# A change to a kernel

A Trainium2 kernel in Tile for eight cores. Each change is traced through the code before it is run; then its result is given, and at the end why.

## The inputs

From the reference program:

~~~python
kernel_name = 'mk_xattn_seq_d2_seqx_r8_cdd753'
~~~

The reference program's inputs, by name, type and shape, before any split over the cores:

~~~text
x: bfloat16 [8, 128, 256]
ctx_2048: bfloat16 [8, 128, 256]
L0_xattn_ln1_w: bfloat16 [256]
L0_xattn_ln1_b: bfloat16 [256]
L0_xattn_ln2_w: bfloat16 [256]
L0_xattn_ln2_b: bfloat16 [256]
L0_xattn_maa_x: bfloat16 [256]
L0_xattn_maa_w1: bfloat16 [256, 160]
L0_xattn_maa_w2: bfloat16 [5, 32, 256]
L0_xattn_maa_stack: bfloat16 [5, 256]
L0_xattn_time_decay: bfloat16 [256]
L0_xattn_decay_w1: bfloat16 [256, 64]
L0_xattn_decay_w2: bfloat16 [64, 256]
L0_xattn_faaaa: bfloat16 [32, 8]
L0_xattn_Wr: bfloat16 [256, 256]
L0_xattn_Wk: bfloat16 [256, 256]
L0_xattn_Wv: bfloat16 [256, 256]
L0_xattn_Wg: bfloat16 [256, 256]
L0_xattn_Wo: bfloat16 [256, 256]
L0_xattn_gn_w: bfloat16 [256]
L0_xattn_gn_b: bfloat16 [256]
L0_xattn_ffn_maa_k: bfloat16 [256]
L0_xattn_ffn_maa_r: bfloat16 [256]
L0_xattn_ffn_Wk: bfloat16 [256, 256]
L0_xattn_ffn_Wr: bfloat16 [256, 256]
L0_xattn_ffn_Wv: bfloat16 [256, 256]
L1_xattn_Wqkv0: bfloat16 [3072, 128]
L1_xattn_Wqkv1: bfloat16 [3072, 128]
L1_xattn_Winj0: bfloat16 [3072, 128]
L1_xattn_Winj1: bfloat16 [3072, 128]
L1_xattn_Wo: bfloat16 [128, 1024]
L1_xattn_bo: bfloat16 [128]
L1_xattn_r_w_bias: bfloat16 [16, 64]
~~~

## The kernel

This version passes the check below. Lines that stand in the diff are not repeated here, as marked.

~~~python
from concourse import mybir
import concourse.bass as bass
from concourse.masks import make_identity
AF = mybir.ActivationFunctionType
ALU = mybir.AluOpType
AX = mybir.AxisListType
BF = mybir.dt.bfloat16
FH = mybir.dt.float16
F32 = mybir.dt.float32
ET = mybir.EngineType
def input_shard_spec():
    c = ("core_a", "core_b", "hbm")
    return {"x": (c, None, None), "ctx_2048": (c, None, None)}
def kernel(tc, ins, outs):
    with tc.sbuf_pool(name="sb", bufs=1) as sb, tc.psum_pool(name="ps", bufs=1) as ps:
        with tc.manual_schedule(engines={ET.PE, ET.Activation, ET.DVE, ET.Pool, ET.SP}):
            _body(tc, ins, outs, sb, ps)
def _body(tc, ins, outs, sb, ps):
    nc = tc.nc
    ins = {k: v[tuple(slice(None) for _ in v.shape)] for k, v in ins.items()}
    P0 = "L0_xattn_"
    P1 = "L1_xattn_"
# ... lines 23 to 29 stand in the diff
    def mms(lst, start=True, stop=True):
        n = len(lst)
        for i, (o, l, r) in enumerate(lst):
            mm(o, l, r, start and i == 0, stop and i == n - 1)
    def v2(ap):
        return ap.rearrange("p (a t) -> p a t", a=2)
    xin = ins["x"][0]
    ctx = ins["ctx_2048"][0]
    def load_vec(eng, name, src, n):
        t = T([128, n], BF, name)
        with nc.allow_non_contiguous_dma(reason="small vector"):
            eng.dma_start(out=t[:], in_=src.rearrange("(a p) -> p a", p=128))
        return t
    def load_T(name, src):
        r, c = src.shape
# ... lines 45 to 51 stand in the diff
    SP.dma_start(out=x[:], in_=xin)
    mw1 = T([128, 2, 160], BF, "mw1")
# ... lines 54 to 80 stand in the diff
    WvT = load_T("WvT", ins[P0 + "Wv"])
# ... lines 82 to 87 stand in the diff
    tdec = load_vec(G, "tdec", ins[P0 + "time_decay"], 2)
    s0 = T([128, 2, 8], BF, "s0")
# ... lines 90 to 166 stand in the diff
    mms([(pw[:, 0:128], dw1[:, e, :], cur[e]) for e in range(2)], stop=False)
    def feat(pf, WT, src, start, stop):
        mms([(pf[:, o * 128:(o + 1) * 128], WT[:, e, o * 128:(o + 1) * 128], src[e]) for o in range(2) for e in range(2)], start, stop)
    xm = {}
    def pm_mm(f, b):
        pm = bank(b, f"pm{f}")
        l = []
        for e in range(2):
            o = pm[:, e * 128:(e + 1) * 128]
            if f < 4:
                l.append((o, w2A[:, f, e * 128:(e + 1) * 128], xA[:]))
            l.append((o, w2B[:, f, e * 128:(e + 1) * 128], xB[:]))
        mms(l)
        return pm
    def xm_tt(f, pm):
# ... lines 182 to 217 stand in the diff
        mms([(pv[:, d * 128:(d + 1) * 128], sel[:, dh * 4 + d, :], vT[:, Ti, :]) for d in range(4)])
        return pv
    pv0 = vexp(0, 0)
    pm3 = pm_mm(3, 2)
    prT = bank(7, "prT")
    feat(prT, WrT, cur, True, False)
    pv1 = vexp(1, 3)
    V.tensor_tensor(ae[0][:, 0:4, 1:128], pv0[:].rearrange("p (d t) -> p d t", d=4)[:, :, 0:127],
                    kT[:, 0:1, 0:127].to_broadcast([128, 4, 127]), ALU.mult)
    xm_tt(3, pm3)
    ve = {}
    def ve_copy(c, pv):
        ve[c] = T([128, 4, 128], BF, f"ve{c}")
        A.copy(ve[c][:], pv[:].rearrange("p (d t) -> p d t", d=4))
    def ae_tt(eng, c):
        Ti, dh = c // 2, c % 2
# ... lines 234 to 247 stand in the diff
    def scan(c):
        Ti, dh = c // 2, c % 2
        S[c] = T([128, 4, 128], BF, f"S{c}")
        V.tensor_tensor_scan(S[c][:].rearrange("p a b -> p (a b)"), wext[Ti][:].rearrange("p a b -> p (a b)"),
                             ae[Ti][:, dh * 4:dh * 4 + 4, :].rearrange("p a b -> p (a b)"), 0.0, ALU.mult, ALU.add)
# ... lines 253 to 336 stand in the diff
    rwf = T([128, 8], F32, "rwf")
# ... lines 338 to 392 stand in the diff
        l = []
        for w in range(2):
# ... lines 395 to 414 stand in the diff
    attn = T([128, 8, 2, 128], FH, "attn")
    attT = T([128, 8, 256], FH, "attT")
    def qk_z(p):
        l = []
        for w in range(2):
# ... lines 420 to 436 stand in the diff
            for par in range(2):
                r0 = par * 64
                mm(s1b[p][par][:, it * 256:(it + 1) * 256], qT[p][r0:r0 + 64, it * 128:(it + 1) * 128], kT1[p][r0:r0 + 64, :], it == 0, it == 1)
    def maxes(p):
# ... lines 441 to 454 stand in the diff
                mm(s2b[p][par][:, jt * 256:(jt + 1) * 256], kT1[p][r0:r0 + 64, jt * 128:(jt + 1) * 128], qT[p][r0:r0 + 64, :], jt == 0)
        for par in range(2):
            r0 = par * 64
            mm(v2(s2b[p][par][:]), hot[r0:r0 + 64, :],
               mT[p][r0:r0 + 64].rearrange("p a b -> p (a b)")[:, None, :].to_broadcast([64, 2, 256]), stop=True)
    def exps(p):
        for par in range(2):
# ... lines 462 to 468 stand in the diff
            for it in range(2):
                o = (it * 2 + par) * 65
                for jt in range(2):
                    mm(po[p][:, o:o + 65], Pt[h][:, jt, it * 128:(it + 1) * 128], v1[:, jt, h, :], n == 0, n == 7)
                    n += 1
    def norm(p):
        ov = po[p][:, 0:260].rearrange("p (g d) -> p g d", d=65)
# ... lines 476 to 535 stand in the diff
            V.tensor_scalar(yh[:, it, :], py[:, it * 128:(it + 1) * 128], mv3[:, it, 0:1], rs3[:, it:it + 1], ALU.subtract, ALU.mult)
            PE.transpose(pyt[:, it, :], yh[:, it, :], idh[:])
        V.tensor_copy(mine[:].rearrange("p (a b) -> p a b", a=2), pyt[:])
        cc.remote_dma_broadcast_einops(every[:], mine[:], remote_sem=recv, repeat="R p f -> S p R f")
        cc.wait_inc(recv, 16, acquire=[every[:]])
    SP.dma_start(out=outs[0][:].rearrange("b p l -> p b l"), in_=every[:])
~~~

## The check

Each version is built for the chip and then run in the instruction-level simulator with its race detector on. The run must end, and the outputs must be finite and agree with the reference within bounds. A version can fail by a data race, a semaphore race, a deadlock, NaN or inf, wrong values, a read of memory that it has not written, or a refusal by the build. The simulator fills memory that was never written with NaN and refuses most reads of bytes that still belong to an earlier tile. Tile gives a tile its slot at its first write; tiles of one tag take their slots in the order in which the code first writes them, while other ready work may be reordered; a deadlock over slots is found when the kernel is built.

## Change 1, to the kernel above

~~~diff
--- before.py
+++ after.py
@@ -23,7 +23,8 @@
     V, A, G, PE, SP = nc.vector, nc.scalar, nc.gpsimd, nc.tensor, nc.sync
     def T(shape, dt, name):
         return sb.tile(shape, dt, name=name)
-    def bank(i, name, shape=(128, 512), dt=F32):
+    def bank(i, name, shape=None, dt=F32):
+        shape = shape or ((128, 260) if i == 4 else (128, 512))
         return ps.tile(list(shape), dt, name=name, tag=f"b{i}")
     def mm(o, l, r, start=False, stop=False):
         PE.matmul(o, l, r, start=start, stop=stop, skip_group_check=True)
@@ -45,7 +46,12 @@
         t = T([128, c // 128, r], BF, name)
         SP.dma_start_transpose(t[:], src)
         return t
-    A.preload_act_table(AF.Sqrt)
+    dmy = T([128, 512], BF, "dmy")
+    V.memset(dmy[:], 0.0)
+    def fill(t, n, cols=512):
+        for _ in range(n):
+            mm(t[:, 0:cols], dmy[:, 0:128], dmy[:, 0:cols], True, True)
+    A.preload_act_table(AF.Abs_reciprocal_sqrt)
     idf = T([128, 128], F32, "idf")
     make_identity(nc, idf[:])
     x = T([128, 256], BF, "x")
@@ -54,27 +60,37 @@
     A.dma_start(out=mw1[:], in_=ins[P0 + "maa_w1"].rearrange("(a p) c -> p a c", p=128))
     ln1w = load_vec(SP, "ln1w", ins[P0 + "ln1_w"], 2)
     ln1b = load_vec(A, "ln1b", ins[P0 + "ln1_b"], 2)
-    mx_x = load_vec(A, "mx_x", ins[P0 + "maa_x"], 2)
+    mx_x = load_vec(G, "mx_x", ins[P0 + "maa_x"], 2)
+    prev1 = load_vec(G, "prev1", ctx[1], 2)
     w2f = T([128, 256], BF, "w2f")
-    A.dma_start(out=w2f[:], in_=ins[P0 + "maa_w2"][0:4].flatten_outer_dims())
-    prev1 = load_vec(G, "prev1", ctx[1], 2)
+    G.dma_start(out=w2f[:], in_=ins[P0 + "maa_w2"][0:4].flatten_outer_dims())
     eps = T([128, 1], F32, "eps")
     V.memset(eps[:], 1e-5)
+    xB = T([128, 128], FH, "xB")
+    V.memset(xB[:], 0.0)
+    V.memset(xB[32:33, :], 1.0)
+    hsel = T([128, 16], BF, "hsel")
+    with nc.allow_low_precision(reason="exact 0/1"):
+        V.tensor_reduce(hsel[:], idf[:].rearrange("p (h d) -> p h d", d=8), AX.X, ALU.add)
+    blk = T([128, 128], BF, "blk")
+    V.tensor_copy(blk[:].rearrange("p (h d) -> p h d", d=8), hsel[:, :, None].to_broadcast([128, 16, 8]))
+    idb = T([128, 128], BF, "idb")
+    V.tensor_copy(idb[:], idf[:])
+    idh = T([128, 128], FH, "idh")
+    V.tensor_copy(idh[:], idf[:])
     w2B = T([128, 5, 256], BF, "w2B")
     V.memset(w2B[:], 0.0)
-    A.dma_start(out=w2B[0:32, 4, :], in_=ins[P0 + "maa_w2"][4])
-    A.dma_start(out=w2B[32:33, :, :], in_=ins[P0 + "maa_stack"].rearrange("(o f) e -> o f e", o=1))
+    msk = T([128, 4], F32, "msk")
+    V.tensor_reduce(msk[:], idf[:].rearrange("p (f c) -> p f c", f=4), AX.X, ALU.add)
+    R = T([128, 1032], BF, "R")
+    A.activation(R[:, 0:1024].rearrange("p (d m) -> p d m", d=8), blk[:, None, :].to_broadcast([128, 8, 128]), AF.Copy, scale=-0.125)
+    sel = T([128, 8, 128], BF, "sel")
+    A.activation(sel[:].rearrange("p d (h k) -> p d h k", k=8),
+                 idb[:].rearrange("p (h d) -> p d h", d=8)[:, :, :, None].to_broadcast([128, 8, 16, 8]), AF.Copy)
     dw1 = T([128, 2, 128], BF, "dw1")
     V.memset(dw1[:, :, 64:128], 0.0)
     dw2 = T([128, 256], BF, "dw2")
     V.memset(dw2[64:128, :], 0.0)
-    xB = T([128, 128], FH, "xB")
-    V.memset(xB[:], 0.0)
-    V.memset(xB[32:33, :], 1.0)
-    mB = T([128, 2, 256], FH, "mB")
-    mA = T([128, 2, 256], FH, "mA")
-    V.memset(mA[:, :, 160:256], 0.0)
-    V.memset(mB[:, :, 160:256], 0.0)
     wext = [T([128, 4, 128], F32, f"wext{i}") for i in range(2)]
     for i in range(2):
         V.memset(wext[i][:, :, 0:1], 0.0)
@@ -82,6 +98,8 @@
     WkT = load_T("WkT", ins[P0 + "Wk"])
     WrT = load_T("WrT", ins[P0 + "Wr"])
     WgT = load_T("WgT", ins[P0 + "Wg"])
+    G.dma_start(out=w2B[0:32, 4, :], in_=ins[P0 + "maa_w2"][4])
+    G.dma_start(out=w2B[32:33, :, :], in_=ins[P0 + "maa_stack"].rearrange("(o f) e -> o f e", o=1))
     with nc.allow_non_contiguous_dma(reason="small rows"):
         G.dma_start(out=dw1[:, :, 0:64], in_=ins[P0 + "decay_w1"].rearrange("(a p) c -> p a c", p=128))
     G.dma_start(out=dw2[0:64, :], in_=ins[P0 + "decay_w2"])
@@ -90,77 +108,61 @@
     with nc.allow_non_contiguous_dma(reason="state"):
         G.dma_start(out=s0[:], in_=ctx[2:10, :].flatten().rearrange("(T p d) -> p T d", p=128, d=8))
     uvec = load_vec(G, "uvec", ins[P0 + "faaaa"].flatten(), 2)
-    gnw = T([128, 256], BF, "gnw")
-    G.dma_start(out=gnw[:], in_=ins[P0 + "gn_w"].rearrange("(o f) -> o f", o=1).to_broadcast([128, 256]))
-    gnb = T([128, 256], BF, "gnb")
-    G.dma_start(out=gnb[:], in_=ins[P0 + "gn_b"].rearrange("(o f) -> o f", o=1).to_broadcast([128, 256]))
+    gnw = load_vec(G, "gnw", ins[P0 + "gn_w"], 2)
+    gnb = load_vec(G, "gnb", ins[P0 + "gn_b"], 2)
     WoT = load_T("WoT", ins[P0 + "Wo"])
     FkT = load_T("FkT", ins[P0 + "ffn_Wk"])
+    fmk = load_vec(SP, "fmk", ins[P0 + "ffn_maa_k"], 2)
     FrT = load_T("FrT", ins[P0 + "ffn_Wr"])
+    fmr = load_vec(SP, "fmr", ins[P0 + "ffn_maa_r"], 2)
+    u = T([128, 256], BF, "u")
+    SP.dma_start(out=u[:], in_=ctx)
     FvT = load_T("FvT", ins[P0 + "ffn_Wv"])
-    fmk = load_vec(SP, "fmk", ins[P0 + "ffn_maa_k"], 2)
-    fmr = load_vec(SP, "fmr", ins[P0 + "ffn_maa_r"], 2)
     ln2w = load_vec(SP, "ln2w", ins[P0 + "ln2_w"], 2)
     ln2b = load_vec(SP, "ln2b", ins[P0 + "ln2_b"], 2)
     prev0 = load_vec(SP, "prev0", ctx[0], 2)
-    u = T([128, 256], BF, "u")
-    SP.dma_start(out=u[:], in_=ctx)
     rwb = load_vec(SP, "rwb", ins[P1 + "r_w_bias"].flatten(), 8)
     bo = load_vec(SP, "bo", ins[P1 + "bo"], 1)
     Wi = [load_T(f"Wi{c}", ins[P1 + f"Winj{c}"]) for c in range(2)]
     Wq = [load_T(f"Wq{c}", ins[P1 + f"Wqkv{c}"]) for c in range(2)]
     W1oT = load_T("W1oT", ins[P1 + "Wo"])
-    idb = T([128, 128], BF, "idb")
-    V.tensor_copy(idb[:], idf[:])
-    idh = T([128, 128], FH, "idh")
-    V.tensor_copy(idh[:], idf[:])
-    msk = T([128, 4], F32, "msk")
-    V.tensor_reduce(msk[:], idf[:].rearrange("p (f c) -> p f c", f=4), AX.X, ALU.add)
-    hsel = T([128, 16], BF, "hsel")
-    with nc.allow_low_precision(reason="exact 0/1"):
-        V.tensor_reduce(hsel[:], idf[:].rearrange("p (h d) -> p h d", d=8), AX.X, ALU.add)
-    blk = T([128, 128], BF, "blk")
-    V.tensor_copy(blk[:].rearrange("p (h d) -> p h d", d=8), hsel[:, :, None].to_broadcast([128, 16, 8]))
+    pt = bank(0, "pt")
+    fill(pt, 7)
     st = T([128, 6], F32, "st")
     mv = T([128, 2], F32, "mv")
-    sd = T([128, 1], F32, "sd")
     rs = T([128, 1], F32, "rs")
+    V.tensor_scalar(R[:].rearrange("p (d r) -> p d r", r=129)[:, :, 0:128].rearrange("p d (h e) -> p d h e", e=8)[:, :, :, 0],
+                    hsel[:, None, :].to_broadcast([128, 8, 16]), 0.875, None, ALU.mult)
     V.bn_stats(st[:], x[:])
     V.bn_aggr(mv[:], st[:])
-    A.activation(sd[:], mv[:, 1:2], AF.Sqrt, bias=eps[:])
-    A.preload_act_table(AF.Exp)
-    lnw = T([128, 2], F32, "lnw")
-    V.tensor_copy(lnw[:], ln1w[:])
-    mxf = T([128, 2, 2], F32, "mxf")
-    V.tensor_copy(mxf[:, 0, :], mx_x[:])
-    V.tensor_scalar(mxf[:, 1, :], mx_x[:], -1.0, 1.0, ALU.mult, ALU.add)
-    V.reciprocal(rs[:], sd[:])
+    A.activation(rs[:], mv[:, 1:2], AF.Abs_reciprocal_sqrt, bias=eps[:])
+    bc = T([128, 128], BF, "bc")
+    V.scalar_tensor_tensor(bc[:], blk[:], -0.125, idb[:], ALU.mult, ALU.add)
     xh = T([128, 256], FH, "xh")
     V.tensor_scalar(xh[:], x[:], mv[:, 0:1], rs[:], ALU.subtract, ALU.mult)
+    mxf = T([128, 2], F32, "mxf")
+    V.tensor_copy(mxf[:], mx_x[:])
     xe = T([128, 2, 130], FH, "xe")
     V.tensor_copy(xe[:, :, 1], prev1[:])
-    w2A = T([128, 4, 256], BF, "w2A")
+    mB = T([128, 2, 160], FH, "mB")
     for e in range(2):
-        A.activation(mB[:, e, 0:160], mw1[:, e, :], AF.Copy, scale=mxf[:, 0, e:e + 1])
-    pt = bank(0, "pt")
+        A.activation(mB[:, e, :], mw1[:, e, :], AF.Copy, scale=mxf[:, e:e + 1])
+    A.preload_act_table(AF.Exp)
     mms([(pt[:, e * 128:(e + 1) * 128], xh[:, e * 128:(e + 1) * 128], idh[:]) for e in range(2)])
-    V.tensor_scalar(xe[:, 1, 2:130], pt[:, 128:256], ln1w[:, 1:2], ln1b[:, 1:2], ALU.mult, ALU.add)
-    A.activation(xe[:, 0, 2:130], pt[:, 0:128], AF.Identity, bias=ln1b[:, 0:1], scale=lnw[:, 0:1])
-    V.tensor_tensor(mA[:, :, 0:160], mw1[:], mB[:, :, 0:160], ALU.subtract)
+    for e in range(2):
+        V.tensor_scalar(xe[:, e, 2:130], pt[:, e * 128:(e + 1) * 128], ln1w[:, e:e + 1], ln1b[:, e:e + 1], ALU.mult, ALU.add)
     cur = [xe[:, e, 2:130] for e in range(2)]
-    prv = [xe[:, e, 1:129] for e in range(2)]
     sx = T([128, 2, 128], FH, "sx")
     V.tensor_tensor(sx[:], xe[:, :, 1:129], xe[:, :, 2:130], ALU.subtract)
     pl = bank(1, "pl")
-    l = []
-    for o in range(2):
-        for e in range(2):
-            l.append((pl[:, o * 128:(o + 1) * 128], mA[:, e, o * 128:(o + 1) * 128], cur[e]))
-            l.append((pl[:, o * 128:(o + 1) * 128], mB[:, e, o * 128:(o + 1) * 128], prv[e]))
-    mms(l)
+    fill(pl, 2, 256)
+    ln = [(pl[0:(128, 32)[o], o * 128:(o + 1) * 128], w_[:, e, o * 128:min(160, o * 128 + 128)], s_[e])
+          for w_, s_ in ((mw1, cur), (mB, [sx[:, 0, :], sx[:, 1, :]])) for o in range(2) for e in range(2)]
+    mms(ln)
     xA = T([128, 128], FH, "xA")
     A.activation(xA[:], pl[:, 0:128], AF.Tanh)
     A.activation(xB[0:32, :], pl[0:32, 128:256], AF.Tanh)
+    w2A = T([128, 4, 256], BF, "w2A")
     for f in (1, 2, 0, 3):
         V.tensor_scalar(w2A[:, f, :], w2f[:], msk[:, f:f + 1], None, ALU.mult)
     pw = bank(0, "pw")
@@ -182,36 +184,33 @@
         t = T([128, 2, 128], FH, f"xm{f}")
         V.tensor_tensor(t[:], v2(pm[:, 0:256]), sx[:], ALU.mult)
         xm[f] = [t[:, e, :] for e in range(2)]
+    pvT = bank(5, "pvT")
+    feat(pvT, WvT, cur, True, False)
     pm1 = pm_mm(1, 2)
     pm2 = pm_mm(2, 3)
-    pvT = bank(5, "pvT")
-    feat(pvT, WvT, cur, True, False)
+    pm0 = pm_mm(0, 4)
     xm_tt(1, pm1)
     xm_tt(2, pm2)
+    xm_tt(0, pm0)
+    ae = [T([128, 8, 128], BF, f"ae{i}") for i in range(2)]
+    for i in range(2):
+        V.tensor_copy(ae[i][:, :, 0], s0[:, i, :])
     mms([(pw[:, 0:128], dw1[:, e, :], xm[1][e]) for e in range(2)], start=False)
     dwT = T([128, 128], FH, "dwT")
     A.activation(dwT[:], pw[:, 0:128], AF.Tanh)
-    pm0 = pm_mm(0, 4)
     feat(pvT, WvT, xm[2], False, True)
     vT = T([128, 2, 128], FH, "vT")
     A.copy(vT[:], v2(pvT[:, 0:256]))
-    xm_tt(0, pm0)
     pw2 = bank(1, "pw2")
     mms([(pw2[:, i * 128:(i + 1) * 128], dw2[:, i * 128:(i + 1) * 128], dwT[:]) for i in range(2)])
     e1 = T([128, 2, 128], F32, "e1")
     A.activation(e1[:, 0, :], pw2[:, 0:128], AF.Exp, bias=tdec[:, 0:1])
-    sel = T([128, 8, 128], BF, "sel")
-    V.tensor_copy(sel[:].rearrange("p d (h k) -> p d h k", k=8),
-                  idb[:].rearrange("p (h d) -> p d h", d=8)[:, :, :, None].to_broadcast([128, 8, 16, 8]))
     pkT = bank(6, "pkT")
     feat(pkT, WkT, cur, True, False)
     feat(pkT, WkT, xm[0], False, True)
     A.activation(wext[0][:, :, 1:128], e1[:, 0:1, 0:127].to_broadcast([128, 4, 127]), AF.Exp, scale=-1.0)
     kT = T([128, 2, 128], FH, "kT")
     V.tensor_copy(kT[:], v2(pkT[:, 0:256]))
-    ae = [T([128, 8, 128], BF, f"ae{i}") for i in range(2)]
-    for i in range(2):
-        V.tensor_copy(ae[i][:, :, 0], s0[:, i, :])
     def vexp(c, b):
         Ti, dh = c // 2, c % 2
         pv = bank(b, f"pv{c}")
@@ -234,14 +233,14 @@
         eng.tensor_tensor(ae[Ti][:, dh * 4:dh * 4 + 4, 1:128], ve[c][:, :, 0:127],
                           kT[:, Ti:Ti + 1, 0:127].to_broadcast([128, 4, 127]), ALU.mult)
     ve_copy(1, pv1)
+    pm4 = pm_mm(4, 4)
     feat(prT, WrT, xm[3], False, True)
-    pm4 = pm_mm(4, 4)
+    pv2 = vexp(2, 5)
+    pv3 = vexp(3, 0)
     rT = T([128, 2, 128], BF, "rT")
     A.copy(rT[:], v2(prT[:, 0:256]))
-    pv2 = vexp(2, 5)
-    pv3 = vexp(3, 0)
+    ve_copy(2, pv2)
     A.activation(e1[:, 1, :], pw2[:, 128:256], AF.Exp, bias=tdec[:, 1:2])
-    ve_copy(2, pv2)
     A.activation(wext[1][:, :, 1:128], e1[:, 1:2, 0:127].to_broadcast([128, 4, 127]), AF.Exp, scale=-1.0)
     S = {}
     pr = {}
@@ -253,84 +252,93 @@
     def prod(c):
         pr[c] = T([128, 4, 128], BF, f"pr{c}")
         V.tensor_tensor(pr[c][:], S[c][:], rT[:, c // 2:c // 2 + 1, :].to_broadcast([128, 4, 128]), ALU.mult)
-    R = T([128, 1032], BF, "R")
-    patt = bank(6, "patt")
+    patt = [bank(6 + i, f"patt{i}") for i in range(2)]
     def red(c):
         Ti, dh = c // 2, c % 2
         for d in range(4):
             o = (dh * 4 + d) * 128
-            mm(patt[:, Ti * 128:(Ti + 1) * 128], pr[c][:, d, :], R[:, o:o + 128], start=(c == 0 and d == 0))
+            mm(patt[Ti][:, 0:128], pr[c][:, d, :], R[:, o:o + 128], start=False, stop=(dh == 1 and d == 3))
+    blkU = T([128, 2, 128], BF, "blkU")
+    for i in range(2):
+        G.tensor_scalar(blkU[:, i, :], blk[:], uvec[:, i:i + 1], None, ALU.mult)
+    lnw2 = T([128, 2], F32, "lnw2")
+    mxs = []
+    for p in range(8):
+        m = T([128, 2, 128], BF, f"mx{p}")
+        G.memset(m[:], 0.0)
+        mxs.append(m)
+    v1 = T([128, 2, 16, 65], FH, "v1")
+    G.memset(v1[:, :, :, 64:65], 1.0)
+    hot = T([128, 128], BF, "hot")
+    G.memset(hot[:], 0.0)
+    G.memset(hot[0:1, :], 1.0)
+    G.memset(hot[64:65, :], 1.0)
+    gnf = T([128, 2, 2], F32, "gnf")
+    G.tensor_scalar(gnf[:, 0, :], gnw[:], 0.5, None, ALU.mult)
+    G.tensor_scalar(gnf[:, 1, :], gnb[:], 0.5, None, ALU.mult)
     scan(0)
     ae_tt(V, 1)
     xm_tt(4, pm4)
-    V.tensor_scalar(R[:, 0:1024].rearrange("p (d m) -> p d m", d=8), blk[:, None, :].to_broadcast([128, 8, 128]), -0.125, None, ALU.mult)
-    V.tensor_scalar(R[:].rearrange("p (d r) -> p d r", r=129)[:, :, 0:128].rearrange("p d (h e) -> p d h e", e=8)[:, :, :, 0],
-                    hsel[:, None, :].to_broadcast([128, 8, 16]), 0.875, None, ALU.mult)
-    prod(0)
-    scan(1)
     pg = bank(2, "pg")
-    mms([(pg[:, 0:256], cur[e], WgT[:, e, :]) for e in range(2)] + [(pg[:, 0:256], xm[4][e], WgT[:, e, :]) for e in range(2)])
+    feat(pg, WgT, cur, True, False)
+    feat(pg, WgT, xm[4], False, True)
     ve_copy(3, pv3)
-    th = T([128, 256], F32, "th")
-    A.activation(th[:], pg[:, 0:256], AF.Tanh, scale=0.5)
-    yg = T([128, 256], F32, "yg")
-    A.copy(yg[:], pg[:, 0:256])
-    A.preload_act_table(AF.Sqrt)
-    red(0)
-    blkU = T([128, 2, 128], BF, "blkU")
-    for i in range(2):
-        G.tensor_scalar(blkU[:, i, :], blk[:], uvec[:, i:i + 1], None, ALU.mult)
-    bc = T([128, 128], BF, "bc")
-    V.scalar_tensor_tensor(bc[:], blk[:], -0.125, idb[:], ALU.mult, ALU.add)
     ae_tt(G, 2)
     rk = T([128, 2, 128], BF, "rk")
     G.tensor_tensor(rk[:], rT[:], kT[:], ALU.mult)
     ae_tt(G, 3)
-    pc = bank(7, "pc")
+    th = T([128, 256], F32, "th")
+    A.activation(th[:], pg[:, 0:256], AF.Tanh, scale=0.5)
+    A.preload_act_table(AF.Abs_reciprocal_sqrt)
+    prod(0)
+    scan(1)
+    pc = bank(3, "pc")
     mms([(pc[:, i * 128:(i + 1) * 128], blkU[:, i, :], rk[:, i, :]) for i in range(2)])
-    prod(1)
-    scan(2)
-    red(1)
     cx = T([128, 2, 128], FH, "cx")
     A.copy(cx[:], v2(pc[:, 0:256]))
     cv = T([128, 2, 128], BF, "cv")
     G.tensor_tensor(cv[:], cx[:], vT[:], ALU.mult)
-    g2 = T([128, 256], F32, "g2")
-    V.scalar_tensor_tensor(g2[:], th[:], 1.0, yg[:], ALU.add, ALU.mult)
+    pn = [bank((0, 5)[i], f"pn{i}") for i in range(2)]
+    g2T = T([128, 2, 128], FH, "g2T")
+    V.scalar_tensor_tensor(g2T[:].rearrange("p a b -> p (a b)"), th[:], 1.0, pg[:, 0:256], ALU.add, ALU.mult)
+    prod(1)
+    scan(2)
+    for i in range(2):
+        mm(patt[i][:, 0:128], cv[:, i, :], bc[:], start=True)
+    red(0)
+    red(1)
+    WoW = [T([128, 2, 256], FH, f"WoW{i}") for i in range(2)]
+    for i in range(2):
+        for e in range(2):
+            A.activation(WoW[i][:, e, :], WoT[:, e, :], AF.Copy, scale=gnf[:, i, e:e + 1])
+    px1 = bank(1, "px1")
+    mms([(px1[:, 0:256], idb[:], x[:])] + [(px1[:, 0:256], g2T[:, e, :], WoW[1][:, e, :]) for e in range(2)], stop=False)
     prod(2)
     scan(3)
+    sq = T([128, 2, 128], F32, "sq")
+    vs = T([128, 2, 16], F32, "vs")
+    rg = T([128, 2, 16], F32, "rg")
+    nrm = T([128, 2, 128], FH, "nrm")
+    agT = T([128, 2, 128], FH, "agT")
+    def gn_a(i):
+        A.activation(sq[:, i, :], patt[i][:, 0:128], AF.Square)
+        V.tensor_reduce(vs[:, i, :], sq[:, i, :].rearrange("p (h d) -> p h d", d=8), AX.X, ALU.add)
+        A.activation(rg[:, i, :], vs[:, i, :], AF.Abs_reciprocal_sqrt, bias=eps[:], scale=0.125)
+    def gn_b(i):
+        V.tensor_tensor(nrm[:, i, :].rearrange("p (h d) -> p h d", d=8), patt[i][:, 0:128].rearrange("p (h d) -> p h d", d=8),
+                        rg[:, i, :, None].to_broadcast([128, 16, 8]), ALU.mult)
+        mm(pn[i][:, 0:128], nrm[:, i, :], idh[:], True, True)
+    def gn_c(i):
+        V.tensor_tensor(agT[:, i, :], pn[i][:, 0:128], g2T[:, i, :], ALU.mult)
+        mm(px1[:, 0:256], agT[:, i, :], WoW[0][:, i, :], stop=(i == 1))
+    fill(pn[0], 3)
     red(2)
-    for i in range(2):
-        mm(patt[:, i * 128:(i + 1) * 128], cv[:, i, :], bc[:])
-    gw = T([128, 256], F32, "gw")
-    V.scalar_tensor_tensor(gw[:], g2[:], 0.5, gnw[:], ALU.mult, ALU.mult)
-    gb = T([128, 256], FH, "gb")
     prod(3)
-    red(3)
-    V.scalar_tensor_tensor(gb[:], g2[:], 0.5, gnb[:], ALU.mult, ALU.mult)
-    px1 = bank(1, "px1")
-    mm(px1[:, 0:256], idb[:], x[:], start=True)
-    pagt = bank(0, "pagt")
-    mms([(pagt[:, e * 128:(e + 1) * 128], gb[:, e * 128:(e + 1) * 128], idh[:]) for e in range(2)], stop=False)
-    sq = T([128, 256], F32, "sq")
-    A.activation(sq[:], patt[:, 0:256], AF.Square)
-    vs = T([128, 32], F32, "vs")
-    V.tensor_reduce(vs[:], sq[:].rearrange("p (h d) -> p h d", d=8), AX.X, ALU.add)
-    sdg = T([128, 32], F32, "sdg")
-    A.activation(sdg[:], vs[:], AF.Sqrt, bias=eps[:], scale=0.125)
-    ag0 = T([128, 256], F32, "ag0")
-    V.tensor_tensor(ag0[:], patt[:, 0:256], gw[:], ALU.mult)
-    rg = T([128, 32], F32, "rg")
-    V.reciprocal(rg[:], sdg[:])
-    ag = T([128, 256], FH, "ag")
-    V.tensor_tensor(ag[:].rearrange("p (h d) -> p h d", d=8), ag0[:].rearrange("p (h d) -> p h d", d=8),
-                    rg[:, :, None].to_broadcast([128, 32, 8]), ALU.mult)
-    mms([(pagt[:, e * 128:(e + 1) * 128], ag[:, e * 128:(e + 1) * 128], idh[:]) for e in range(2)], start=False)
-    agT = T([128, 2, 128], FH, "agT")
-    A.copy(agT[:, 0, :], pagt[:, 0:128])
-    V.tensor_copy(agT[:, 1, :], pagt[:, 128:256])
-    mms([(px1[:, 0:256], agT[:, e, :], WoT[:, e, :]) for e in range(2)], start=False)
-    lnw2 = T([128, 2], F32, "lnw2")
+    fk = [T([128, 2, 256], FH, f"fk{i}") for i in range(2)]
+    fr = [T([128, 2, 256], FH, f"fr{i}") for i in range(2)]
+    fmf = T([128, 2, 2], F32, "fmf")
+    G.tensor_copy(fmf[:, 0, :], fmk[:])
+    G.tensor_copy(fmf[:, 1, :], fmr[:])
     G.tensor_copy(lnw2[:], ln2w[:])
     xe2 = T([128, 2, 130], FH, "xe2")
     G.tensor_copy(xe2[:, :, 1], prev0[:])
@@ -338,55 +346,23 @@
     G.tensor_scalar(rwf[:], rwb[:], 0.125, None, ALU.mult)
     bof = T([128, 1], F32, "bof")
     G.tensor_copy(bof[:], bo[:])
-    fk = [T([128, 2, 256], FH, f"fk{i}") for i in range(2)]
-    fr = [T([128, 2, 256], FH, f"fr{i}") for i in range(2)]
-    for (AB, W_, m_) in ((fk, FkT, fmk), (fr, FrT, fmr)):
+    for j, (AB, W_) in enumerate(((fk, FkT), (fr, FrT))):
         for e in range(2):
-            G.tensor_scalar(AB[1][:, e, :], W_[:, e, :], m_[:, e:e + 1], None, ALU.mult)
+            A.activation(AB[1][:, e, :], W_[:, e, :], AF.Copy, scale=fmf[:, j, e:e + 1])
         G.tensor_tensor(AB[0][:], W_[:], AB[1][:], ALU.subtract)
-    mxs = []
-    for p in range(8):
-        m = T([128, 2, 128], BF, f"mx{p}")
-        G.memset(m[:], 0.0)
-        mxs.append(m)
-    v1 = T([128, 2, 16, 65], FH, "v1")
-    G.memset(v1[:, :, :, 64:65], 1.0)
+    A.activation(sq[:, 0, :], patt[0][:, 0:128], AF.Square)
+    red(3)
+    A.activation(sq[:, 1, :], patt[1][:, 0:128], AF.Square)
+    for i in range(2):
+        V.tensor_reduce(vs[:, i, :], sq[:, i, :].rearrange("p (h d) -> p h d", d=8), AX.X, ALU.add)
+        A.activation(rg[:, i, :], vs[:, i, :], AF.Abs_reciprocal_sqrt, bias=eps[:], scale=0.125)
+    fill(pn[0], 2)
+    gn_b(0)
+    gn_b(1)
+    gn_c(0)
+    gn_c(1)
     def uc(c):
         return u[:, c * 128:(c + 1) * 128]
-    st2 = T([128, 6], F32, "st2")
-    mv2 = T([128, 2], F32, "mv2")
-    sd2 = T([128, 1], F32, "sd2")
-    rs2 = T([128, 1], F32, "rs2")
-    V.bn_stats(st2[:], px1[:, 0:256])
-    V.bn_aggr(mv2[:], st2[:])
-    A.activation(sd2[:], mv2[:, 1:2], AF.Sqrt, bias=eps[:])
-    A.preload_act_table(AF.Exp)
-    V.reciprocal(rs2[:], sd2[:])
-    xh2 = T([128, 256], FH, "xh2")
-    V.tensor_scalar(xh2[:], px1[:, 0:256], mv2[:, 0:1], rs2[:], ALU.subtract, ALU.mult)
-    pt2 = bank(2, "pt2")
-    mms([(pt2[:, e * 128:(e + 1) * 128], xh2[:, e * 128:(e + 1) * 128], idh[:]) for e in range(2)])
-    V.tensor_scalar(xe2[:, 0, 2:130], pt2[:, 0:128], ln2w[:, 0:1], ln2b[:, 0:1], ALU.mult, ALU.add)
-    A.activation(xe2[:, 1, 2:130], pt2[:, 128:256], AF.Identity, bias=ln2b[:, 1:2], scale=lnw2[:, 1:2])
-    cur2 = [xe2[:, e, 2:130] for e in range(2)]
-    prv2 = [xe2[:, e, 1:129] for e in range(2)]
-    pk = bank(3, "pk")
-    l = []
-    for o in range(2):
-        for e in range(2):
-            l.append((pk[:, o * 128:(o + 1) * 128], fk[0][:, e, o * 128:(o + 1) * 128], cur2[e]))
-            l.append((pk[:, o * 128:(o + 1) * 128], fk[1][:, e, o * 128:(o + 1) * 128], prv2[e]))
-    mms(l)
-    prr = bank(5, "prr")
-    mms([(prr[:, 0:256], cur2[e], fr[0][:, e, :]) for e in range(2)] + [(prr[:, 0:256], prv2[e], fr[1][:, e, :]) for e in range(2)])
-    r1 = T([128, 2, 128], FH, "r1")
-    V.tensor_scalar(r1[:], v2(pk[:, 0:256]), 0.0, 0.7071067811865476, ALU.max, ALU.mult)
-    kk = T([128, 2, 128], FH, "kk")
-    V.tensor_tensor(kk[:], r1[:], r1[:], ALU.mult)
-    thr = T([128, 256], F32, "thr")
-    A.activation(thr[:], prr[:, 0:256], AF.Tanh, scale=0.5)
-    pkv = bank(4, "pkv")
-    mms([(pkv[:, 0:256], kk[:, e, :], FvT[:, e, :]) for e in range(2)])
     pj = {}
     def qk_u(p, b):
         pj[p] = bank(b, f"pq{p}")
@@ -395,20 +371,47 @@
             o0 = w * 1024 + p * 128
             l += [(pj[p][:, w * 256 + c * 128:w * 256 + (c + 1) * 128], Wi[c][:, 0, o0:o0 + 128], uc(c)) for c in range(2)]
         mms(l, stop=False)
+    st2 = T([128, 6], F32, "st2")
+    mv2 = T([128, 2], F32, "mv2")
+    rs2 = T([128, 1], F32, "rs2")
+    V.bn_stats(st2[:], px1[:, 0:256])
+    V.bn_aggr(mv2[:], st2[:])
+    A.activation(rs2[:], mv2[:, 1:2], AF.Abs_reciprocal_sqrt, bias=eps[:])
+    A.preload_act_table(AF.Exp)
+    xh2 = T([128, 256], FH, "xh2")
+    V.tensor_scalar(xh2[:], px1[:, 0:256], mv2[:, 0:1], rs2[:], ALU.subtract, ALU.mult)
+    pt2 = bank(2, "pt2")
+    fill(pt2, 4)
+    mms([(pt2[:, e * 128:(e + 1) * 128], xh2[:, e * 128:(e + 1) * 128], idh[:]) for e in range(2)])
+    V.tensor_scalar(xe2[:, 0, 2:130], pt2[:, 0:128], ln2w[:, 0:1], ln2b[:, 0:1], ALU.mult, ALU.add)
+    A.activation(xe2[:, 1, 2:130], pt2[:, 128:256], AF.Identity, bias=ln2b[:, 1:2], scale=lnw2[:, 1:2])
+    cur2 = [xe2[:, e, 2:130] for e in range(2)]
+    prv2 = [xe2[:, e, 1:129] for e in range(2)]
+    pk = bank(3, "pk")
+    l = []
+    for e in range(2):
+        for o in range(2):
+            l.append((pk[:, o * 128:(o + 1) * 128], fk[0][:, e, o * 128:(o + 1) * 128], cur2[e]))
+            l.append((pk[:, o * 128:(o + 1) * 128], fk[1][:, e, o * 128:(o + 1) * 128], prv2[e]))
+    mms(l)
+    prr = bank(5, "prr")
+    mms([(prr[:, 0:256], cur2[e], fr[0][:, e, :]) for e in range(2)] + [(prr[:, 0:256], prv2[e], fr[1][:, e, :]) for e in range(2)])
+    kk = T([128, 2, 128], FH, "kk")
+    V.scalar_tensor_tensor(kk[:].rearrange("p a b -> p (a b)"), pk[:, 0:256], 0.0, pk[:, 0:256], ALU.max, ALU.mult)
+    thr = T([128, 256], F32, "thr")
+    A.activation(thr[:], prr[:, 0:256], AF.Tanh, scale=0.5)
+    pkv = bank(4, "pkv")
+    mms([(pkv[:, 0:256], kk[:, e, :], FvT[:, e, :]) for e in range(2)])
     qk_u(0, 6)
     qk_u(1, 7)
     tmp = T([128, 256], F32, "tmp")
     V.scalar_tensor_tensor(tmp[:], thr[:], 1.0, pkv[:, 0:256], ALU.add, ALU.mult)
     z = T([128, 256], FH, "z")
-    V.tensor_tensor(z[:], tmp[:], px1[:, 0:256], ALU.add)
+    V.scalar_tensor_tensor(z[:], tmp[:], 0.5, px1[:, 0:256], ALU.mult, ALU.add)
     zb = T([128, 256], FH, "zb")
     G.tensor_scalar(zb[:], z[:], bof[:], None, ALU.add)
     every = T([128, 8, 256], BF, "every")
     mine = T([128, 256], BF, "mine")
-    hot = T([128, 128], BF, "hot")
-    G.memset(hot[:], 0.0)
-    G.memset(hot[0:1, :], 1.0)
-    G.memset(hot[64:65, :], 1.0)
     def zc(c):
         return z[:, c * 128:(c + 1) * 128]
     qT, kT1 = {}, {}
@@ -420,17 +423,20 @@
             o0 = w * 1024 + p * 128
             l += [(pj[p][:, w * 256 + c * 128:w * 256 + (c + 1) * 128], Wq[c][:, 0, o0:o0 + 128], zc(c)) for c in range(2)]
         mms(l, start=False)
-    def qk_evac(p):
+    def q_evac(p):
         qT[p] = T([128, 256], FH, f"q{p}")
         A.activation(qT[p][:], pj[p][:, 0:256], AF.Identity, bias=rwf[:, p:p + 1], scale=0.125)
+    def k_evac(p):
         kT1[p] = T([128, 256], FH, f"k{p}")
         V.tensor_copy(kT1[p][:], pj[p][:, 256:512])
-    def v_proj(hf, c, b):
-        pvv = bank(b, f"pvv{hf}{c}")
+    pvv = {}
+    def v_mm(hf, c):
+        pvv[hf, c] = bank(7, f"pvv{hf}{c}")
         o0 = 2048 + hf * 512
-        mms([(pvv[:], uc(c), Wi[c][:, 0, o0:o0 + 512]), (pvv[:], zc(c), Wq[c][:, 0, o0:o0 + 512])])
-        A.copy(v1[:, c, hf * 8:(hf + 1) * 8, 0:64], pvv[:].rearrange("p (h d) -> p h d", d=64))
-    s1b, s2b, po, mT, Pt = {}, {}, {}, {}, {}
+        mms([(pvv[hf, c][:], uc(c), Wi[c][:, 0, o0:o0 + 512]), (pvv[hf, c][:], zc(c), Wq[c][:, 0, o0:o0 + 512])])
+    def v_evac(hf, c):
+        A.copy(v1[:, c, hf * 8:(hf + 1) * 8, 0:64], pvv[hf, c][:].rearrange("p (h d) -> p h d", d=64))
+    s1b, s2b, po, mT, Pt, pmx, ptt = {}, {}, {}, {}, {}, {}, {}
     def s1(p):
         s1b[p] = [bank((2 * p + par) % 3, f"s1_{p}_{par}") for par in range(2)]
         for it in range(2):
@@ -441,14 +447,15 @@
         with nc.allow_low_precision(reason="max rounded to bf16"):
             for par in range(2):
                 V.tensor_reduce(mxs[p][:, :, 64 * par], s1b[p][par][:].rearrange("p (i j) -> p i j", i=2), AX.X, ALU.max, negate=True)
-    def tm(p, b):
-        pm = bank(b, f"pmx{p}", (128, 2, 128), BF)
+    def tm(p):
+        pmx[p] = ps.tile([128, 2, 128], BF, name=f"pmx{p}", tag="tm")
         for it in range(2):
-            PE.transpose(pm[:, it, :], mxs[p][:, it, :], idb[:])
+            PE.transpose(pmx[p][:, it, :], mxs[p][:, it, :], idb[:])
+    def tm_evac(eng, p):
         mT[p] = T([128, 2, 128], BF, f"mT{p}")
-        V.tensor_copy(mT[p][:], pm[:])
+        (A.copy if eng is A else V.tensor_copy)(mT[p][:], pmx[p][:])
     def s2(p):
-        s2b[p] = [bank(3 + par, f"s2_{p}_{par}") for par in range(2)]
+        s2b[p] = [bank((3, 5)[par], f"s2_{p}_{par}") for par in range(2)]
         for jt in range(2):
             for par in range(2):
                 r0 = par * 64
@@ -462,7 +469,7 @@
             Pt[2 * p + par] = T([128, 2, 256], BF, f"P{2 * p + par}")
             A.activation(Pt[2 * p + par][:], v2(s2b[p][par][:]), AF.Exp)
     def pv(p):
-        po[p] = bank(5, f"po{p}")
+        po[p] = bank(4, f"po{p}")
         n = 0
         for par in range(2):
             h = 2 * p + par
@@ -476,60 +483,71 @@
         rc = T([128, 4], F32, f"rc{p}")
         V.reciprocal(rc[:], ov[:, :, 64])
         V.tensor_tensor(attn[:, p].rearrange("p i (h d) -> p (i h) d", d=64), ov[:, :, 0:64], rc[:, :, None].to_broadcast([128, 4, 64]), ALU.mult)
-    def ptr(p, b):
-        pp = bank(b, f"ptr{p}", (128, 2, 128), FH)
+    def ptr(p):
+        ptt[p] = bank(7, f"ptr{p}", (128, 2, 128), FH)
         for it in range(2):
-            PE.transpose(pp[:, it, :], attn[:, p, it, :], idh[:])
-        A.copy(v2(attT[:, p, :]), pp[:])
+            PE.transpose(ptt[p][:, it, :], attn[:, p, it, :], idh[:])
+    def ptr_evac(p):
+        A.copy(v2(attT[:, p, :]), ptt[p][:])
     def collective_ctx():
         return tc.collective(replica_groups=[list(range(8))], shared_outs=[every[:]], sems=1)
     with collective_ctx() as cc:
         (recv,) = cc.sems
         qk_z(0)
-        qk_evac(0)
+        q_evac(0)
+        k_evac(0)
         qk_z(1)
-        qk_evac(1)
-        vu = [(0, 0), (0, 1), (1, 0), (1, 1)]
-        for s in range(1, 11):
-            if s - 1 < 8:
-                s1(s - 1)
-                maxes(s - 1)
+        q_evac(1)
+        k_evac(1)
+        py = None
+        for s in range(0, 11):
+            if s < 8:
+                s1(s)
+                maxes(s)
+            if 0 <= s - 1 < 8:
+                s2(s - 1)
+                exps(s - 1)
+            if s + 2 < 8:
+                qk_u(s + 2, 6)
+                qk_z(s + 2)
+            if s < 4:
+                v_mm(s // 2, s % 2)
+            if 0 <= s - 3 < 8:
+                ptr(s - 3)
             if 0 <= s - 2 < 8:
-                s2(s - 2)
-                exps(s - 2)
-            if s + 1 < 8:
-                qk_u(s + 1, 6)
-                qk_z(s + 1)
-                qk_evac(s + 1)
-            if s <= 2:
-                v_proj(0, s - 1, 7)
-            elif s <= 4 + 1 and s >= 4:
-                v_proj(1, s - 4, 7)
+                pv(s - 2)
+            if s < 8:
+                tm(s)
+                tm_evac(A, s)
+            if s < 4:
+                v_evac(s // 2, s % 2)
             if 0 <= s - 3 < 8:
-                pv(s - 3)
-            if s - 1 < 8:
-                tm(s - 1, 7)
-            if 0 <= s - 3 < 8:
-                norm(s - 3)
-                ptr(s - 3, 6)
-            if s == 9:
-                A.preload_act_table(AF.Sqrt)
-        py = bank(0, "py")
-        l = [(py[:, it * 128:(it + 1) * 128], zb[:, it * 128:(it + 1) * 128], idh[:]) for it in range(2)]
-        for n in range(8):
-            for it in range(2):
-                l.append((py[:, it * 128:(it + 1) * 128], attT[:, n, it * 128:(it + 1) * 128], W1oT[:, n, :]))
-        mms(l)
+                ptr_evac(s - 3)
+            if s + 2 < 8:
+                k_evac(s + 2)
+                q_evac(s + 2)
+            if 0 <= s - 2 < 8:
+                norm(s - 2)
+            if s == 8:
+                A.preload_act_table(AF.Abs_reciprocal_sqrt)
+            if s == 6:
+                py = bank(6, "py")
+                mms([(py[:, it * 128:(it + 1) * 128], zb[:, it * 128:(it + 1) * 128], idh[:]) for it in range(2)], stop=False)
+                for n in range(3):
+                    for it in range(2):
+                        mm(py[:, it * 128:(it + 1) * 128], attT[:, n, it * 128:(it + 1) * 128], W1oT[:, n, :])
+            if s >= 6:
+                n = s - 3
+                for it in range(2):
+                    mm(py[:, it * 128:(it + 1) * 128], attT[:, n, it * 128:(it + 1) * 128], W1oT[:, n, :], stop=(n == 7))
         st3 = T([128, 2, 6], F32, "st3")
         mv3 = T([128, 2, 2], F32, "mv3")
-        sd3 = T([128, 2], F32, "sd3")
         rs3 = T([128, 2], F32, "rs3")
         for it in range(2):
             V.bn_stats(st3[:, it, :], py[:, it * 128:(it + 1) * 128])
         for it in range(2):
             V.bn_aggr(mv3[:, it, :], st3[:, it, :])
-        A.activation(sd3[:], mv3[:, :, 1], AF.Sqrt, bias=eps[:])
-        V.reciprocal(rs3[:], sd3[:])
+        A.activation(rs3[:], mv3[:, :, 1], AF.Abs_reciprocal_sqrt, bias=eps[:])
         yh = T([128, 2, 128], FH, "yh")
         pyt = bank(1, "pyt", (128, 2, 128), FH)
         for it in range(2):
~~~

### Trace

1. The diff, hunk by hunk.
 - Hunk 1: `bank` gives tag b4 the shape (128, 260), other tags (128, 512).
 - Hunk 2: zero tile `dmy`, helper `fill`, table preload changed.
 - Hunk 3: DMA queues moved; `xB`, `hsel`, `blk`, `idb`, `idh`, `msk`, `R`, `sel` built early; `mA` gone.
 - Hunks 4 and 5: `w2B` loads moved; `gnw`, `gnb` become column vectors; `mB` is 160 wide; `pl` is computed from `mw1`, `cur`, `mB`, `sx`.
 - Hunks 6 and 7: `pvT`, `pm0`, `ae`, `pm4`, `pv2`, `pv3` reordered.
 - Hunk 8: `patt` split over b6 and b7, gate transposed, `WoW`, `pn` on b0 and b5, `px1` on b1.
 - Hunks 9 and 10: FFN weights on ScalarE, `kk` in one instruction, `z` takes 0.5.
 - Hunks 11 to 14: q, k and v evacuations split from matmuls; `pvv` and `ptt` on b7; `pmx` on a new tag "tm"; `s2` on b3 and b5; `po` on b4; the loop runs s = 0..10; `py` on b6.

2. The `pl` group: does every addend start from a cleared bit? The first matmul is `pl[0:128, 0:128]` with start. The Trainium skill's PSUM page says such a matmul clears the bits of the whole bank on the quadrants it writes, here all four. The 32-partition part `pl[0:32, 128:256]` then overwrites first and adds later. In values, (mw1 − mB)·cur + mB·prv equals mw1·cur + mB·sx. Closed.

3. `R` and its diagonal: ScalarE writes columns 0..1023 with −0.125·blk, then VectorE writes d·129 + 8h, at most 903 + 120 = 1023, with 0.875. Columns 1024..1031 are never read by `red`, whose last slice ends at 1024. Closed.

4. `patt`: `red` now uses start=False everywhere. The opener is `mm(patt[i][:, 0:128], cv[:, i, :], bc[:], start=True)`, which stands before `red(0)` on the tensor queue. `patt[0]` is complete after `red(1)`, before its Square. b6 and b7 held `pkT` and `prT`, both copied out earlier (`kT`, `rT`). Closed.

5. The gate: `feat(pg, WgT, ...)` gives [feature, t]; `g2T`, `gnf` per feature and `WoW` = WoT·0.5·gn agree with that layout. `mm(pn[i], nrm, idh)` transposes to [feature, t], and `agT` multiplies there. `px1` opens with the x matmul and closes at `gn_c(1)`. The layout holds.

6. `V.scalar_tensor_tensor(kk..., pk[:, 0:256], 0.0, pk[:, 0:256], ALU.max, ALU.mult)`: both tensor inputs are in PSUM. The Trainium skill's PSUM page states that a VectorE instruction may take at most one tensor input from there, and that the second is read as zeros without an error. Whether the builder or the simulator objects is not shown. On the stated rule, this is a fault in values or in legality. The algebra itself is right: relu² with 0.5 later in `z`.

7. PSUM space: tags b0..b7 and "tm" make nine. Byte-packed this is 7·2048 + 1040 + 512 = 15888 of 16384, which fits. With every tile padded to a bank it is 9 banks of 8. The kernel uses `psum_pool`, whose padding the printed lines do not show. If b4 and "tm" share a bank, `tm_evac` on ScalarE and `norm` on VectorE read one bank, and nothing printed orders them. Both stay possible faults.

8. The loop, slots with bufs=1. Each tag has one slot, so the first write of a new tile waits for the last reader of the old one.
 - s = 0: `s1(0)` on b0 and b1, `qk_u(2, 6)` after `pq0` was evacuated, `v_mm(0,0)` on b7 after `pq1` was evacuated, `tm(0)`, `tm_evac(A, 0)`, `v_evac(0,0)`, then `k_evac(2)`, `q_evac(2)`.
 - s = 1: `s1(1)` on b2 and b0, with b0 read by `maxes(0)`. `s2(0)` on b3 and b5 needs `mT[0]`, written. `v_mm(0,1)` follows `v_evac(0,0)`.
 - s = 2: `pv(0)` on b4 needs `v1` of hf 0, both halves copied out at s = 0 and 1. `v_mm(1,0)` then `v_evac(1,0)`.
 No cycle in these trips.

9. Trip s = 3: does `ptr` meet a live `pvv`? `if s < 4` holds, so `v_mm(1, 1)` writes `pvv11` in b7. `0 <= s - 3 < 8` also holds, so `ptr(0)` follows at once, with `ptt[p] = bank(7, f"ptr{p}", ...)`. Its first transpose needs b7, whose only slot belongs to `pvv11` until `v_evac(1, 1)` has read it. On the tensor queue the order is `v_mm(1,1)`, `ptr(0)`, `pv(1)`, `tm(3)`. On the scalar queue it is `exps(2)`, `tm_evac(A, 3)`, `v_evac(1,1)`, `ptr_evac(0)`.

10. Could the wait be met? `ptr(0)` waits for `v_evac(1,1)`. `v_evac(1,1)` stands behind `tm_evac(A, 3)` on ScalarE, which the skill calls strict FIFO. `tm_evac(A, 3)` reads `pmx[3]`, written by `tm(3)`, which stands behind `ptr(0)` on the tensor queue, where matmuls start in program order. That closes a ring: ptr(0) → v_evac(1,1) → tm_evac(3) → tm(3) → ptr(0). Only moving `tm(3)` ahead of `ptr(0)`, or `v_evac` ahead of `tm_evac`, would open it. The kernel runs under `tc.manual_schedule` with all five engines named, which points to the written order being kept. The finding is a slot deadlock.

11. Do other trips share it? At s ≥ 4 there is no `v_mm`; `ptr(s-3)` follows `ptr_evac(s-4)` of the trip before. At s = 6, `py` takes b6 after `pq7`, evacuated at s = 5; `qk_u(s+2)` ends at s = 5. At s = 10 the last `attT[:, 7]` is written before its matmul. Only s = 3 is affected.

12. Weighing: the ring at s = 3 follows from the printed order on two queues and one slot of b7, with the written order kept. The two-PSUM-input instruction and the ninth tag could be refused earlier, but that rests on unseen builder behaviour. The forecast is a deadlock over the b7 slot, found when the kernel is built.

Verdict before the run: it deadlocks (chance of passing: 12 in 100).

### Result

The version was refused by the build.

~~~text
AssertionError: scalar_tensor_tensor: in0 and in1 cannot both be in PSUM; an instruction reads at most one non-scalar input from PSUM (copy one to SBUF first)
~~~

## Trying a fix

Step 6 found this fault: in the `kk` line `in0` and `in1` are both `pk[:, 0:256]` in PSUM. A repair has to supply the ReLU from SBUF. Steps 9 and 10 found a ring over b7; `v_evac` moves ahead of `ptr` to open it too.

~~~diff
--- before.py
+++ after.py
@@ -398,5 +398,7 @@
     mms([(prr[:, 0:256], cur2[e], fr[0][:, e, :]) for e in range(2)] + [(prr[:, 0:256], prv2[e], fr[1][:, e, :]) for e in range(2)])
     kk = T([128, 2, 128], FH, "kk")
-    V.scalar_tensor_tensor(kk[:].rearrange("p a b -> p (a b)"), pk[:, 0:256], 0.0, pk[:, 0:256], ALU.max, ALU.mult)
+    r1 = T([128, 2, 128], FH, "r1")
+    V.tensor_scalar(r1[:], v2(pk[:, 0:256]), 0.0, None, ALU.max)
+    V.tensor_tensor(kk[:], r1[:], r1[:], ALU.mult)
     thr = T([128, 256], F32, "thr")
     A.activation(thr[:], prr[:, 0:256], AF.Tanh, scale=0.5)
@@ -513,4 +515,5 @@
             if s < 4:
                 v_mm(s // 2, s % 2)
+                v_evac(s // 2, s % 2)
             if 0 <= s - 3 < 8:
                 ptr(s - 3)
@@ -520,6 +523,4 @@
                 tm(s)
                 tm_evac(A, s)
-            if s < 4:
-                v_evac(s // 2, s % 2)
             if 0 <= s - 3 < 8:
                 ptr_evac(s - 3)
~~~

`r1` reads one PSUM input and `kk` squares it from SBUF, leaving the 0.5 to `z`. At s = 3 `v_evac(1, 1)` now waits only for `v_mm(1, 1)` and older scalar work, so `ptr(0)` gets b7. The cost is 512 bytes of SBUF per partition. The main risk left is the ninth PSUM tag: nine whole banks would not fit, while the 15888 packed bytes would. That makes a pass somewhat likelier than not. Chance of passing: 62 in 100.

The patched version was refused by the build.

~~~text
ValueError: Not enough space for pool "ps" with 18 kb per partition, max_allocated=0 in MemoryType.PSUM. There was 8 banks left
Pool allocated at kernel.py:15
~~~

### A second try, on top of the first

The `kk` refusal is gone; the space fault of step 7, which it hid, now shows. Pool `ps` asks for 18 kb per partition, which is nine slots of 2 kb, with 8 banks left. The slots are b0 to b7 and the tag "tm" that the change added in `tm`; the 260-column b4 saves nothing, as each slot takes a whole bank. A repair can drop a tag. b7 held `pmx` before the change and holds only briefly used tiles in the loop. In the patched order, though, `tm(s)` would then wait for `ptr_evac(s - 3)`, which stands behind `tm_evac(A, s)` on ScalarE, which waits for `tm(s)`. So `ptr_evac` has to follow `ptr` at once.

~~~diff
--- before.py
+++ after.py
@@ -451,5 +451,5 @@
                 V.tensor_reduce(mxs[p][:, :, 64 * par], s1b[p][par][:].rearrange("p (i j) -> p i j", i=2), AX.X, ALU.max, negate=True)
     def tm(p):
-        pmx[p] = ps.tile([128, 2, 128], BF, name=f"pmx{p}", tag="tm")
+        pmx[p] = bank(7, f"pmx{p}", (128, 2, 128), BF)
         for it in range(2):
             PE.transpose(pmx[p][:, it, :], mxs[p][:, it, :], idb[:])
@@ -518,4 +518,5 @@
             if 0 <= s - 3 < 8:
                 ptr(s - 3)
+                ptr_evac(s - 3)
             if 0 <= s - 2 < 8:
                 pv(s - 2)
@@ -523,6 +524,4 @@
                 tm(s)
                 tm_evac(A, s)
-            if 0 <= s - 3 < 8:
-                ptr_evac(s - 3)
             if s + 2 < 8:
                 k_evac(s + 2)
~~~

Eight tags of one bank each take 16 kb and fit. On b7 every trip now runs `v_mm`, `v_evac`, `ptr`, `ptr_evac`, `tm`, `tm_evac`, so each tile is read before the next is written and no wait points forward. `attT` is still written before `py` reads it. No value changes. What remains is a fault not yet reached by the build, in the reordered gate, the new activation table or the simulator's race check, which weighs less. Chance of passing: 82 in 100.

The patched version passed the check.

The run confirms that `kk` builds with `r1` and that eight tags fit; nothing was run on a chip. The patch cures both refusals. It gives up the separate "tm" slot and late `v_evac` and `ptr_evac`; no run tested those moves alone. "on b7 every trip" is false: `if s < 4:` bounds `v_mm`. The first try's "has to supply the ReLU from SBUF" is too strict: it is enough that one of the two inputs comes from SBUF. The second try's "at once" is too strict as well: `ptr_evac` need only stand ahead of `tm_evac` on ScalarE. By the printed order `pmx` could share b4 with `norm` ahead of `tm`; no run tried this.

## Why change 1 failed

A VectorE instruction takes at most one tensor input from PSUM; the first message and the Trainium skill's PSUM page both say so. Before the change `r1` stood between `pk` and the product, so the product read SBUF only.

The second rule is space: each PSUM tag takes at least one whole bank, and there are eight. The kernel kept to it while `pmx` used a numbered bank; the 260-column shape of b4 frees nothing for a ninth tag.

On a chip. The build refuses this version, so no program exists and nothing reaches a chip.

The trace in hindsight. Step 6 reached the cause of the first message and cited the rule. Step 12 went wrong in the ranking: it set step 6 aside as resting on "unseen builder behaviour" and put the slot ring first. An operand pair printed in full and forbidden by a stated rule holds on any schedule, and the call is built before the loop's instructions are.

Step 7 left the ninth tag open between packed bytes and padded banks. The second run settles it: the tags are padded, so nine do not fit, and this was a second fault of the change.

The ring of steps 9 and 10 follows from the printed order at s = 3 if that order is kept. The "Only" of step 10 is too strong: `tm_evac` on VectorE, or another bank for `ptr`, would open the ring too. Whether the build would have reported it is not shown: the first try had already moved `v_evac`, and the patched version passed without that order. Step 8's claim that the trips through s = 2 have no cycle is not contradicted.

To carry over. When a change fuses two VectorE operations into one `scalar_tensor_tensor`, check which memory each tensor input is in, the same slice given twice included: at most one may be PSUM. Count the PSUM tags in whole banks, not in packed bytes. Rank the refusal of a call ahead of a slot deadlock further on. No run here shows whether pool space or a slot deadlock is reported first.
